# A change to a kernel

A Trainium2 kernel in raw Bass. Each change is traced through the code before it is run; then its result is given, and at the end why.

## The inputs

From the reference program:

~~~python
kernel_name = 'mk_flamingo_gated_d4_seqx_r8_a0c88b'
~~~

The reference program's inputs, by name, type and shape:

~~~text
x: float32 [8, 256, 128]
ctx_1024: float32 [8, 256, 128]
g_xattn: float32 [4]
g_ffn: float32 [4]
L0_xattn_random_features: float32 [8, 32]
L0_ffn_W_qkv: float32 [128, 384]
L0_ffn_b_qkv: float32 [384]
L0_ffn_W_gate: float32 [128, 8]
L0_ffn_b_gate: float32 [8]
L0_ffn_W_experts: float32 [8, 128, 128]
L0_ffn_b_experts: float32 [8, 128]
L1_xattn_Wq: float32 [128, 512]
L1_xattn_Wkv: float32 [128, 1024]
L1_xattn_Wout: float32 [512, 128]
L1_xattn_bout: float32 [128]
L1_ffn_w_router: float32 [128, 8]
L1_ffn_fc1_w: float32 [8, 128, 256]
L1_ffn_fc2_w: float32 [8, 128, 128]
L1_ffn_gate_w: float32 [128, 256]
L1_ffn_up_w: float32 [128, 256]
L1_ffn_down_w: float32 [256, 128]
L2_xattn_Wq: float32 [128, 128]
L2_xattn_bq: float32 [128]
L2_xattn_Wk: float32 [128, 128]
L2_xattn_bk: float32 [128]
L2_xattn_Wv: float32 [128, 128]
L2_xattn_bv: float32 [128]
L2_xattn_Wo: float32 [128, 128]
L2_xattn_bo: float32 [128]
L2_ffn_shared_w1: float32 [128, 512]
L2_ffn_shared_b1: float32 [512]
L2_ffn_shared_w2: float32 [512, 128]
L2_ffn_shared_b2: float32 [128]
L2_ffn_router_w: float32 [128, 8]
L2_ffn_router_b: float32 [8]
L2_ffn_exp_w1: float32 [8, 128, 512]
L2_ffn_exp_b1: float32 [8, 512]
L2_ffn_exp_w2: float32 [8, 512, 128]
L2_ffn_exp_b2: float32 [8, 128]
L3_xattn_Wq: float32 [128, 128]
L3_xattn_bq: float32 [128]
L3_xattn_Wk: float32 [128, 128]
L3_xattn_bk: float32 [128]
L3_xattn_Wv: float32 [128, 128]
L3_xattn_bv: float32 [128]
L3_xattn_Wo: float32 [128, 128]
L3_xattn_bo: float32 [128]
L3_ffn_sim_matrix: float32 [128, 16]
L3_ffn_gates: float32 [16]
L3_ffn_q_proj: float32 [16, 128, 128]
L3_ffn_k_proj: float32 [16, 128, 128]
L3_ffn_v_proj: float32 [16, 128, 128]
L3_ffn_o_proj: float32 [16, 128, 128]
~~~

## The kernel

This version passes the check below. Parts that the changes do not touch are left out, as marked.

~~~python
from contextlib import ExitStack
import numpy as np
import concourse.bass as bass
from concourse import mybir
F32, BF16 = mybir.dt.float32, mybir.dt.bfloat16
ACT = mybir.ActivationFunctionType
ALU = mybir.AluOpType
AX = mybir.AxisListType
NB, T, D = 8, 256, 128
P = 128
NT = T // P
H, HD = 16, 8
# ... lines 13 to 21 left out
RF_SCALE = float(D) ** -0.25
# ... lines 23 to 61 left out
        self.sem, self.n = sem, 0
# ... lines 63 to 88 left out
    def sem(self, name):
        if name not in self.sems:
            s = self.ctx.enter_context(self.nc.semaphore(name))
            self.first = s.num if self.first is None else min(self.first, s.num)
            self.last = s.num if self.last is None else max(self.last, s.num)
            self.sems[name] = s
        return self.sems[name]
# ... lines 96 to 107 left out
    def at(self, s, lag, r):
        u, rest = divmod(s - self.first - r, self.rounds)
        return u - lag if s >= self.first and rest == 0 and 0 <= u - lag < self.count else -1
    def close(self, s):
        return s - self.closing_from if s >= self.closing_from else -1
class TopSelect(Units):
# ... lines 114 to 173 left out
    def copy_pT(self, act, u):
# ... lines 175 to 177 left out
        self.k.nc.scalar.activation(self.pT[:, u % 2, :, :], self.banks[2][:, :], ACT.Copy).then_inc(self.pT_copied, 1)
class LayerNorm:
    def __init__(self, k, side, tag, x, bank):
        self.k, self.x, self.bank = k, x, bank
# ... lines 182 to 198 left out
    def pool(self, pool):
        pool.wait_ge(self.var_ready, 1)
        self.k.nc.gpsimd.tensor_tensor(self.rstd[:, :], self.var[:, :], self.k.half[:, 0:NT],
# ... lines 202 to 206 left out
    def act(self, act):
        act.wait_ge(self.turned, NT)
        self.k.nc.scalar.activation(self.yT[:, :], self.bank[:, 0:T], ACT.Copy).then_inc(self.yT_ready, 1)
class Performer(Units):
# ... lines 211 to 213 left out
        self.k, self.x, self.ctxT, self.ctx_tok, self.banks, self.load = k, x, ctxT, ctx_tok, banks, load
# ... lines 215 to 277 left out
    def act(self, act, s):
        nc, b = self.k.nc, self.banks
        if s == 1:
            self.ln.act(act)
            for half in range(2):
                act.wait_ge(self.proj_ready, 2 * half + 2)
                nc.scalar.activation(self.kf[:, 2 * half:2 * half + 2, :], b[2 + half][:, :], ACT.Exp, bias=self.k.kbias[:, 0:1],
                                     scale=RF_SCALE).then_inc(self.exp_ready, 1)
        if s == 2:
            for half in range(2):
                act.wait_ge(self.proj_ready, NG + 2 * half + 2)
                nc.scalar.activation(self.qf[:, 2 * half:2 * half + 2, :], b[half][:, :], ACT.Exp,
                                     scale=RF_SCALE).then_inc(self.exp_ready, 1)
        u = self.at(s, 1, 0)
        if u >= 0:
# ... lines 293 to 295 left out
            nc.scalar.activation(self.a[u % 4], b[u % 2][:, 0:3 * P], ACT.Copy).then_inc(self.a_copied, 1)
        u = self.at(s, 3, 0)
        if u >= 0 and u % HG == HG - 1:
            g = u // HG
            act.wait_ge(self.pv_done, 2 * g + 2)
            nc.scalar.activation(self.oT[:, g, :], b[2][:, (g % 2) * T:(g % 2 + 1) * T], ACT.Copy).then_inc(self.oT_copied, 1)
# ... lines 302 to 307 left out
    def pool(self, pool, s):
# ... lines 309 to 315 left out
        if s == 2:
            for half in range(2):
                pool.wait_ge(self.exp_ready, half + 1)
                v = self.kf[:, 2 * half:2 * half + 2, :]
# ... lines 320 to 352 left out
class HeadAttention(TopSelect):
# ... lines 354 to 356 left out
        self.k, self.x, self.banks, self.topk, self.layer, self.gate = k, x, banks, topk, layer, gate
# ... lines 358 to 437 left out
    def copy_pT(self, act, u):
# ... lines 439 to 441 left out
        self.k.nc.scalar.activation(self.pT[u % 4], self.banks[2][:, :].rearrange("p (k t) -> p k t", k=NT),
                                    ACT.Copy).then_inc(self.pT_copied, 1)
# ... lines 444 to 469 left out
    def act(self, act, s):
# ... lines 471 to 473 left out
        for what in self.projected(s):
            act.wait_ge(self.proj, self.order.index(what) + 1)
            if what == "v":
                e = nc.scalar.activation(self.v[:, :, :, 0:HD], b[3][:, 0:NT * D].rearrange("p (j h d) -> p j h d", j=NT, d=HD),
                                         ACT.Copy)
            elif what == "k":
                e = nc.scalar.activation(self.kT, b[2][:, 0:T], ACT.Identity, bias=self.k.w[f"bk{L}"])
            else:
                e = nc.scalar.activation(self.qT, b[0][:, 0:T], ACT.Identity, bias=self.k.bq_scaled[f"bq{L}"][:, :], scale=HD ** -0.5)
# ... lines 483 to 493 left out
        if u >= 0 and u % HG == HG - 1:
            g = u // HG
            act.wait_ge(self.pv_done, 2 * g + 2)
            nc.scalar.activation(self.oT[:, g, :], b[3][:, (g % 2) * T:(g % 2 + 1) * T], ACT.Copy).then_inc(self.oT_copied, 1)
        if self.close(s) == 3:
            act.wait_ge(self.o_turned, 1)
            nc.scalar.activation(self.otT[:, :], b[2][:, 0:T], ACT.Copy).then_inc(self.otT_ready, 1)
# ... lines 501 to 539 left out
class PlainHeads(Units):
    RING = 4
    def __init__(self, k, side, layer, x, ctxT, banks, tag, gate=None, router=None, before=None):
        self.name = f"heads{layer}"
        self.k, self.x, self.banks, self.layer, self.gate = k, x, banks, layer, gate
        self.before = before
# ... lines 546 to 668 left out
    def act(self, act, s):
# ... lines 670 to 672 left out
        for what in self.projected(s):
            act.wait_ge(self.proj, self.order.index(what) + 1)
            if what == "v":
                e = nc.scalar.activation(self.v[:, :, :, 0:HD], b[1][:, 0:NT * D].rearrange("p (j h d) -> p j h d", j=NT, d=HD),
                                         ACT.Copy)
            elif what == "k":
                e = nc.scalar.activation(self.kT, b[2][:, 0:T], ACT.Identity, bias=self.k.w[f"bk{L}"])
            else:
                e = nc.scalar.activation(self.qT, b[3][:, 0:T], ACT.Identity, bias=self.k.bq_scaled[f"bq{L}"][:, :], scale=HD ** -0.5)
# ... lines 682 to 696 left out
        if u >= 0:
# ... lines 698 to 700 left out
            nc.scalar.activation(self.pT[u % 4], b[2][:, :].rearrange("p (k t) -> p k t", k=NT), ACT.Copy).then_inc(self.pT_copied, 1)
        u = self.at(s, 3, 0)
        if u >= 0 and u % HG == HG - 1:
            g = u // HG
            act.wait_ge(self.pv_done, 2 * g + 2)
            nc.scalar.activation(self.oT[:, g, :], b[3][:, (g % 2) * T:(g % 2 + 1) * T], ACT.Copy).then_inc(self.oT_copied, 1)
        if self.close(s) == 3:
            act.wait_ge(self.o_turned, 1)
            nc.scalar.activation(self.otT[:, :], b[2][:, 0:T], ACT.Copy).then_inc(self.otT_ready, 1)
# ... lines 710 to 747 left out
class WideAttention(TopSelect):
# ... lines 749 to 751 left out
        self.k, self.x, self.ctxT, self.banks, self.gate = k, x, ctxT, banks, gate
# ... lines 753 to 830 left out
    def act(self, act, s):
        nc, b = self.k.nc, self.banks
        if s == 0:
            for half in range(2):
                act.wait_ge(self.proj, 2 * half + 2)
                nc.scalar.activation(self.kT[:, 2 * half:2 * half + 2, :], b[2 + half][:, :], ACT.Copy).then_inc(self.proj_copied, 1)
        if s == 1:
            self.ln.act(act)
            for j in range(NT):
                act.wait_ge(self.proj, 4 + j + 1)
                nc.scalar.activation(self.v[:, j, :, 0:HD1], b[2 + j][:, :].rearrange("p (h d) -> p h d", d=HD1),
                                     ACT.Copy).then_inc(self.proj_copied, 1)
        if s == 2:
            for half in range(2):
                act.wait_ge(self.proj, 6 + 2 * half + 2)
                nc.scalar.activation(self.qT[:, 2 * half:2 * half + 2, :], b[2 * half][:, :], ACT.Copy,
                                     scale=HD1 ** -0.5).then_inc(self.proj_copied, 1)
# ... lines 848 to 857 left out
        if u >= 0:
            act.wait_ge(self.rden_ready, u + 1)
            for j in range(NT):
                e = nc.scalar.activation(self.o[:, j, u * HD1:(u + 1) * HD1], b[3][:, j * (HD1 + 1):j * (HD1 + 1) + HD1],
                                         ACT.Copy, scale=self.rden[:, u, j:j + 1])
            e.then_inc(self.o_ready, 1)
        if self.close(s) == 0:
            for j in range(NT):
                act.wait_ge(self.back, j + 1)
                nc.scalar.activation(self.otT[:, j, :, :], b[2 * j][:, :], ACT.Copy).then_inc(self.otT_ready, 1)
# ... lines 868 to 895 left out
class Router:
    def __init__(self, k, side, tag, kind, lhsT, weight, bias, bank, t_bank):
        self.k, self.kind, self.lhsT, self.weight, self.bias, self.bank, self.t_bank = k, kind, lhsT, weight, bias, bank, t_bank
# ... lines 899 to 926 left out
    def act_turn(self, act):
        act.wait_ge(self.turned, 1)
        self.k.nc.scalar.activation(self.combT[:, :], self.t_bank[:, 0:T], ACT.Copy).then_inc(self.combT_ready, 1)
# ... lines 930 to 967 left out
class LinearExperts(Units):
    PART = 4
    def __init__(self, k, side, x, out, att, banks, gate, before):
        self.name = "linear"
        self.k, self.x, self.out, self.att, self.banks, self.gate, self.before = k, x, out, att, banks, gate, before
# ... lines 973 to 976 left out
        self.y_ps, self.bias_ps, self.acc_ready = k.sem(n + "y_ps"), k.sem(n + "bias_ps"), k.sem(n + "acc")
        self.parts = E8 // self.PART
        self.units(2, NT * self.parts, 1, 0, 1)
    def products(self, pe, u):
        j, part = divmod(u, self.parts)
        self.k.nc.tensor.matmul(self.banks[2 + part][:, :], self.yT[:, j * P:(j + 1) * P],
                                self.k.w["exp0"][:, part * 512:(part + 1) * 512], start=True, stop=True).then_inc(self.y_ps, 1)
    def pe(self, pe, s):
        nc, w, b = self.k.nc, self.k.w, self.banks
        if s == 0:
            self.att.pe_back(pe)
            for u in range(self.parts):
                self.products(pe, u)
        if s == 2:
            pe.wait_ge(self.att.o_ready, NT)
            for j in range(NT):
                mm = nc.tensor.matmul(b[0][:, j * D:(j + 1) * D], self.rt.combT[:, j * P:(j + 1) * P], w["bias0"],
                                      start=True, stop=True)
            mm.then_inc(self.bias_ps, 1)
        u = self.at(s, 1, 0) + self.parts
        if self.parts <= u < self.count:
            pe.wait_ge(self.acc_ready, self.PART * (u - self.parts + 1))
            self.products(pe, u)
    def act(self, act, s):
        pass
    def pool(self, pool, s):
        pass
    def dve(self, dve, s):
        nc = self.k.nc
        if s == 1:
            self.att.dve_normalise(dve)
        u = self.at(s, 0, 0)
        if u >= 0:
            j, part = divmod(u, self.parts)
            if u == 0:
                dve.wait_ge(self.att.o_ready, NT)
            dve.wait_ge(self.y_ps, u + 1)
            for i in range(self.PART):
                e = self.PART * part + i
                if u > 0 or i > 0:
                    dve.wait_ge(self.acc_ready, self.PART * u + i)
                first = self.att.o if e == 0 else self.acc
                nc.vector.scalar_tensor_tensor(out=self.acc[:, j, :], in0=self.banks[2 + part][:, i * D:(i + 1) * D],
                                               scalar=self.rt.comb[:, j, e:e + 1], in1=first[:, j, :], op0=ALU.mult,
                                               op1=ALU.add).then_inc(self.acc_ready, 1)
        if self.close(s) == 0:
            dve.wait_ge(self.acc_ready, E8 * NT)
            dve.wait_ge(self.bias_ps, 1)
            self.chain.link(dve, nc.vector.tensor_tensor(
                self.acc[:, :, :], self.acc[:, :, :], self.banks[0][:, 0:NT * D].rearrange("p (j d) -> p j d", j=NT), ALU.add))
            if self.before is not None:
                dve.wait_ge(self.before.stored, 16)
            self.chain.link(dve, nc.vector.scalar_tensor_tensor(out=self.out[:, :, :], in0=self.acc[:, :, :],
                                                                scalar=self.k.tg[:, self.gate:self.gate + 1], in1=self.x[:, :, :],
                                                                op0=ALU.mult, op1=ALU.add))
class WeightedSum:
    def __init__(self, k, side, tag, comb):
        self.k, self.comb = k, comb
        self.acc, self.part = k.sb(f"moe_acc{side}", [P, NT, D]), k.sb(f"moe_part{side}", [P, 2, NT, D])
        n = f"sum{side}{tag}_"
        self.taken, self.added = k.sem(n + "taken"), k.sem(n + "added")
    def act_first(self, y):
        self.k.nc.scalar.activation(self.acc[:, :, :], y, ACT.Copy).then_inc(self.taken, 1)
    def act_expert(self, act, e, y):
        if e >= 2:
            act.wait_ge(self.added, e - 1)
        for j in range(NT):
            ins = self.k.nc.scalar.activation(self.part[:, e % 2, j, :], y[:, j * D:(j + 1) * D], ACT.Copy,
                                              scale=self.comb[:, j, e:e + 1])
        ins.then_inc(self.taken, 1)
    def pool_expert(self, pool, e):
        pool.wait_ge(self.taken, e + 2)
        if e >= 1:
            pool.wait_ge(self.added, e)
        self.k.nc.gpsimd.tensor_tensor(self.acc[:, :, :], self.acc[:, :, :], self.part[:, e % 2, :, :],
                                       ALU.add).then_inc(self.added, 1)
class GatedExperts(Units):
    def __init__(self, k, side, x, banks, gate):
        self.name = "gated"
        self.k, self.x, self.banks, self.gate = k, x, banks, gate
        self.ln = LayerNorm(k, side, "a", x, banks[0])
        self.rt = Router(k, side, "a", "top", self.ln.yT, "router1", None, banks[2], banks[3])
        buf = Workspace(k, side)
        self.th, self.hT = buf.p[:, 0, :, :], buf.p[:, 1, :, :]
        self.sum = WeightedSum(k, side, "a", self.rt.comb)
# ... lines 1062 to 1068 stand in the diff
        pe.wait_ge(self.hT_ready, self.N)
        pe.wait_ge(self.sum.taken, E8 + 1)
    def pe(self, pe, s):
        nc, w, b = self.k.nc, self.k.w, self.banks
        if s == 1:
            self.ln.pe(pe)
        if s == 2:
            pe.wait_ge(self.ln.yT_ready, 1)
            self.rt.pe_logits(pe)
        u = self.at(s, 0, 0)
        if u >= 0:
            if u >= 2:
                pe.wait_ge(self.hT_ready, u - 1)
            if u < 2:
                pw, gw = w["gate_w"][:, u * D:(u + 1) * D], w["up_w"][:, u * D:(u + 1) * D]
            else:
                pw, gw = (w["fc1"][:, (2 * (u - 2) + i) * D:(2 * (u - 2) + i + 1) * D] for i in range(2))
            nc.tensor.matmul(b[u % 2][:, 0:T], pw, self.ln.yT[:, :], start=True, stop=True)
            nc.tensor.matmul(b[u % 2][:, T:2 * T], gw, self.ln.yT[:, :], start=True, stop=True).then_inc(self.h_ps, 1)
        if s == 5:
            self.rt.pe_turn(pe)
        u = self.at(s, 2, 0)
        if u == 1:
            pe.wait_ge(self.rt.combT_ready, 1)
            pe.wait_ge(self.hT_ready, 2)
            for j in range(NT):
                for c in range(2):
                    mm = nc.tensor.matmul(b[2][:, j * D:(j + 1) * D], self.hT[:, c, j * P:(j + 1) * P],
                                          w["down_w"][:, c * D:(c + 1) * D], start=(c == 0), stop=(c == 1))
            mm.then_inc(self.y_ps, 1)
        if u >= 2:
            pe.wait_ge(self.hT_ready, u + 1)
            if u >= 3:
                pe.wait_ge(self.sum.taken, u - 2)
            for j in range(NT):
                mm = nc.tensor.matmul(b[3 - u % 2][:, j * D:(j + 1) * D], self.hT[:, u % 2, j * P:(j + 1) * P],
                                      w["fc2"][:, (u - 2) * D:(u - 1) * D], start=True, stop=True)
            mm.then_inc(self.y_ps, 1)
    def act(self, act, s):
        nc = self.k.nc
        if s == 1:
            self.ln.act(act)
        if s == 3:
            self.rt.act_exp(act)
        if s == 5:
            self.rt.act_turn(act)
        u = self.at(s, 0, 0)
        if u >= 0:
# ... lines 1117 to 1122 stand in the diff
            act.wait_ge(self.y_ps, 1)
            self.sum.act_first(self.banks[2][:, 0:NT * D])
        if u >= 2:
            act.wait_ge(self.y_ps, u)
            self.sum.act_expert(act, u - 2, self.banks[3 - u % 2])
# ... lines 1128 to 1133 stand in the diff
    def dve(self, dve, s):
        nc, b = self.k.nc, self.banks
        if s == 0:
            self.ln.dve_stats(dve)
        if s == 1:
            self.ln.dve_scale(dve)
        if s == 3:
            self.rt.dve_max(dve)
        if s == 4:
# ... lines 1143 to 1157 stand in the diff
                                                                scalar=self.k.tg[:, self.gate:self.gate + 1], in1=self.x[:, :, :],
                                                                op0=ALU.mult, op1=ALU.add))
class GeluExperts(Units):
    def __init__(self, k, side, x, banks, gate, weights):
        self.name = "gelu"
        self.weights = weights
        self.k, self.x, self.banks, self.gate = k, x, banks, gate
        self.ln = LayerNorm(k, side, "c", x, banks[0])
        self.rt = Router(k, side, "b", "renorm", self.ln.yT, "router2", "br2", banks[2], banks[3])
        buf = Workspace(k, side)
        self.hT = [buf.kT, buf.qT]
        self.sum = WeightedSum(k, side, "b", self.rt.comb)
        n = f"gelu{side}_"
        self.chain = Chain(k.sem(n + "dve"))
        self.h_ps, self.hT_ready, self.y_ps = k.sem(n + "h_ps"), k.sem(n + "hT"), k.sem(n + "y_ps")
        self.N = 1 + E8
        self.units(3, self.N, 2, 4, 1)
    def pe(self, pe, s):
        nc, w, b = self.k.nc, self.k.w, self.banks
        if s == 1:
            self.ln.pe(pe)
        if s == 2:
            pe.wait_ge(self.ln.yT_ready, 1)
            self.rt.pe_logits(pe)
        u = self.at(s, 0, 0)
        if u >= 0:
            if u == 0 and self.weights is not None:
                pe.wait_ge(self.weights, 16)
            for c in range(FF2):
                if u >= 1 and c % 2 == 0:
                    pe.wait_ge(self.hT_ready, FF2 * (u - 1) + c + 2)
                mm = nc.tensor.matmul(b[c // 2][:, (c % 2) * T:(c % 2 + 1) * T], w["w1"][:, (u * FF2 + c) * 128:(u * FF2 + c + 1) * 128],
                                      self.ln.yT[:, :], start=True, stop=True)
                if c % 2 == 1:
                    mm.then_inc(self.h_ps, 1)
        if s == 5:
            self.rt.pe_turn(pe)
        u = self.at(s, 1, 1)
        if u >= 0:
            if u == 0:
                pe.wait_ge(self.rt.combT_ready, 1)
            if u >= 2:
                pe.wait_ge(self.sum.taken, u - 1)
            pe.wait_ge(self.hT_ready, FF2 * (u + 1))
            for j in range(NT):
                out = b[2 + u % 2][:, j * D:(j + 1) * D]
                if u == 0:
                    nc.tensor.matmul(out, self.rt.combT[:, j * P:(j + 1) * P], w["bias2"], start=True, stop=False)
                for c in range(FF2):
                    mm = nc.tensor.matmul(out, self.hT[u % 2][:, c, j * P:(j + 1) * P],
                                          w["w2"][:, (u * FF2 + c) * 128:(u * FF2 + c + 1) * 128],
                                          start=(u > 0 and c == 0), stop=(c == FF2 - 1))
            mm.then_inc(self.y_ps, 1)
    def act(self, act, s):
        nc = self.k.nc
        if s == 1:
            self.ln.act(act)
        if s == 3:
            self.rt.act_exp(act)
        if s == 5:
            self.rt.act_turn(act)
        u = self.at(s, 0, 0)
        if u >= 0:
            for c in range(FF2):
                act.wait_ge(self.h_ps, 2 * u + c // 2 + 1)
                if u >= 2 and c == 0:
                    act.wait_ge(self.y_ps, u - 1)
                nc.scalar.activation(self.hT[u % 2][:, c, :], self.banks[c // 2][:, (c % 2) * T:(c % 2 + 1) * T], ACT.Gelu,
                                     bias=self.k.w["b1"][:, u * FF2 + c:u * FF2 + c + 1]).then_inc(self.hT_ready, 1)
        u = self.at(s, 2, 0)
        if u == 0:
            act.wait_ge(self.y_ps, 1)
            self.sum.act_first(self.banks[2][:, 0:NT * D])
        if u >= 1:
            act.wait_ge(self.y_ps, u + 1)
            self.sum.act_expert(act, u - 1, self.banks[2 + u % 2])
    def pool(self, pool, s):
        if s == 0:
            self.ln.pool(pool)
        u = self.at(s, 2, 1)
# ... lines 1238 to 1254 left out
class MixedAttention(Units):
# ... lines 1256 to 1258 left out
        self.k, self.x, self.batch, self.bank, self.gate, self.weights = k, x, batch, bank, gate, weights
# ... lines 1260 to 1363 left out
    def act(self, act, s):
# ... lines 1365 to 1376 left out
        if s == 5:
            act.wait_ge(self.turned, 1)
            nc.scalar.activation(self.wT[:, :], b[:, 0:T], ACT.Copy).then_inc(self.wT_ready, 1)
        i = self.at(s, 0, 0)
        if i >= 0:
            act.wait_ge(self.wb_ps, i + 1)
            nc.scalar.activation(self.wb[:, 2 * i:2 * i + 2, :], b[:, :], ACT.Copy).then_inc(self.wb_ready, 1)
        if self.after_z(s) == self.PAIRS - 1:
            act.wait_ge(self.qkv_ps, 1)
            nc.scalar.activation(self.qT, b[:, 0:T], ACT.Copy, scale=D ** -0.5).then_inc(self.qkv_copied, 1)
            nc.scalar.activation(self.kT, b[:, T:2 * T], ACT.Copy).then_inc(self.qkv_copied, 1)
        c = self.close(s)
        if c == 0:
            act.wait_ge(self.qkv_ps, 2)
            nc.scalar.activation(self.v[:, :, :], b[:, 0:NT * D], ACT.Copy).then_inc(self.qkv_copied, 1)
# ... lines 1392 to 1396 left out
        if c == 4:
            act.wait_ge(self.pT_ps, 1)
            nc.scalar.activation(self.pT, b[:, :].rearrange("p (k t) -> p k t", k=NT), ACT.Copy).then_inc(self.pT_copied, 1)
        if c == 5:
            act.wait_ge(self.o_ps, 1)
            nc.scalar.activation(self.oT, b[:, 0:T], ACT.Copy).then_inc(self.o_copied, 1)
# ... lines 1403 to 1405 left out
    def pool(self, pool, s):
# ... lines 1407 to 1409 left out
        if s == 2:
            pool.wait_ge(self.rn_in, 1)
            nc.gpsimd.tensor_tensor(self.rn[:, :], self.ssq[:, :], self.k.half[:, 0:NT], ALU.pow).then_inc(self.rn_ready, 1)
# ... lines 1413 to 1546 left out
    assert order is None or [order.count(letter) for letter in "QPM"] == [len(lane) for lane in lanes + [[]]][0:3]
# ... lines 1548 to 1576 left out
def flamingo(nc, dram):
    with ExitStack() as ctx:
# ... lines 1579 to 1595 left out
        at = 0
# ... lines 1597 to 1608 left out
        k.half, k.tg, k.kbias = k.sb("minus_half", [P, E16]), k.sb("tanh_g", [P, 8]), k.sb("k_stab", [P, 1])
# ... lines 1610 to 1615 left out
        th = k.sb("setup_tanh", [P, E16])
# ... lines 1617 to 1628 left out
        with nc.Block() as block:
# ... lines 1630 to 1638 left out
            def _(pool):
                nc.gpsimd.memset(k.half[:, :], -0.5).then_inc(preset, 1)
# ... lines 1641 to 1651 left out
                nc.gpsimd.tensor_tensor(simn[:, :], simsq[:, :], k.half[:, :], ALU.pow).then_inc(simn_ready, 1)
            @block.vector
            def _(dve):
# ... lines 1655 to 1670 left out
                v.tensor_scalar(k.sig[:, :], th[:, :], 0.5, 0.5, ALU.mult, ALU.add)
# ... lines 1672 to 1686 left out
            def _(act):
                act.wait_ge(weights_in["const"], 16)
                nc.scalar.activation(k.ident16[:, :], k.w["ident"], ACT.Copy)
                nc.scalar.activation(k.part_rows16[:, :], k.w["part_rows"], ACT.Copy)
# ... lines 1691 to 1693 left out
                nc.scalar.activation(th[:, :], k.psum[3][:, 0:E16], ACT.Tanh, scale=0.5).then_inc(gates_th, 1)
# ... lines 1695 to 1778 left out
~~~

## The check

Each version is built for the chip and then run in the instruction-level simulator with its race detector on. The run must end, and the outputs must be finite and agree with the reference within bounds. A version can fail by a data race, a semaphore race, a deadlock, NaN or inf, wrong values, a read of memory that it has not written, or a refusal by the build. The simulator fills memory that was never written with NaN and refuses most reads of bytes that still belong to an earlier tile.

## Change 1, to the kernel above

~~~diff
--- before.py
+++ after.py
@@ -1062,7 +1062,7 @@
         n = f"moe{side}_"
         self.chain = Chain(k.sem(n + "dve"))
         self.h_ps, self.th_ready, self.u_ready = k.sem(n + "h_ps"), k.sem(n + "th"), k.sem(n + "u")
-        self.hT_ready, self.y_ps = k.sem(n + "hT"), k.sem(n + "y_ps")
+        self.hT_ready, self.y_ps, self.half_ready = k.sem(n + "hT"), k.sem(n + "y_ps"), k.sem(n + "half")
         self.N = 2 + E8
         self.units(3, self.N, 1, 3, 1)
     def wait_banks(self, pe):
@@ -1117,6 +1117,8 @@
             act.wait_ge(self.h_ps, u + 1)
             if u >= 2:
                 act.wait_ge(self.hT_ready, u - 1)
+                act.wait_ge(self.y_ps, u - 2 if u > 3 else 1)
+            nc.scalar.activation(self.hT[:, u % 2, :], self.banks[u % 2][:, T:2 * T], ACT.Copy, scale=0.5).then_inc(self.half_ready, 1)
             nc.scalar.activation(self.th[:, u % 2, :], self.banks[u % 2][:, 0:T], ACT.Tanh, scale=0.5).then_inc(self.th_ready, 1)
         u = self.at(s, 2, 0)
         if u == 1:
@@ -1128,6 +1130,12 @@
     def pool(self, pool, s):
         if s == 0:
             self.ln.pool(pool)
+        u = self.at(s, 1, 0)
+        if u >= 0:
+            pool.wait_ge(self.half_ready, u + 1)
+            pool.wait_ge(self.u_ready, u + 1)
+            hT = self.hT[:, u % 2, :]
+            self.k.nc.gpsimd.tensor_tensor(hT, hT, self.th[:, u % 2, :], ALU.mult).then_inc(self.hT_ready, 1)
         u = self.at(s, 3, 0)
         if u >= 2:
             self.sum.pool_expert(pool, u - 2)
@@ -1143,15 +1151,11 @@
             self.rt.dve_choose(dve)
         u = self.at(s, 1, 0)
         if u >= 0:
+            dve.wait_ge(self.half_ready, u + 1)
             dve.wait_ge(self.th_ready, u + 1)
             th = self.th[:, u % 2, :]
             nc.vector.scalar_tensor_tensor(out=th, in0=th, scalar=1.0, in1=b[u % 2][:, 0:T], op0=ALU.add,
                                            op1=ALU.mult).then_inc(self.u_ready, 1)
-            dve.wait_ge(self.u_ready, u + 1)
-            if u >= 2:
-                dve.wait_ge(self.y_ps, u - 2 if u > 3 else 1)
-            nc.vector.scalar_tensor_tensor(out=self.hT[:, u % 2, :], in0=th, scalar=0.5, in1=b[u % 2][:, T:2 * T],
-                                           op0=ALU.mult, op1=ALU.mult).then_inc(self.hT_ready, 1)
         if self.close(s) == 0:
             dve.wait_ge(self.sum.added, E8)
             self.chain.link(dve, nc.vector.scalar_tensor_tensor(out=self.x[:, :, :], in0=self.sum.acc[:, :, :],
~~~

### Trace

1. The hunks, all in `GatedExperts`.
- Hunk 1: adds semaphore `half_ready` ("moe{side}_half").
- Hunk 2 (ScalarE, `at(s, 0, 0)`): adds a wait on `y_ps` for u >= 2, and a Copy with scale 0.5 from `banks[u % 2][:, T:2 * T]` into `hT[:, u % 2, :]`, incrementing `half_ready`, ahead of the Tanh.
- Hunk 3 (GpSimd, `at(s, 1, 0)`): waits on `half_ready` and `u_ready`, computes `hT * th` in place, increments `hT_ready`.
- Hunk 4 (VectorE): adds a wait on `half_ready`; removes the second `scalar_tensor_tensor` with its waits on `u_ready` and `y_ps`.

2. Values. With p = `b[:, 0:T]` and g = `b[:, T:2 * T]`, the old code gave ((th + 1)·p · 0.5) · g. The new code gives (0.5·g) · ((th + 1)·p), the same product. The dtype of `buf.p` is left out. If it is bf16, 0.5·g is rounded once more before the product, an error of the same size as the rounding `hT` already had.

3. Operands. The GpSimd operands `hT` and `th` are both slices of `buf.p`, from `Workspace`, so no PSUM bank reaches GpSimd. Both have shape `[:, u % 2, :]`, and `th` is filled from T columns, as `hT` is. ScalarE reads PSUM and writes SBUF, which is legal. One more semaphore is small growth, and the total cannot be formed from the printed lines.

4. Schedule. `LinearExperts` calls `units(2, NT * self.parts, 1, 0, 1)`, where the second argument is the count; the body of `units` is left out. The names in `at` are first, count, rounds. For `units(3, self.N, 1, 3, 1)` that reads first = 3, count = N, rounds = 1, and `GeluExperts` with `at(s, 1, 1)` and a third argument of 2 agrees. The slices `w["exp0"][:, part * 512:...]` with PART = 4 and the name E8 give E8 = 8, so N = 10. Lag 0 handles u = s − 3, lag 1 u = s − 4, lag 2 u = s − 5, lag 3 u = s − 6.

5. The `y_ps` counts. TensorE increments `y_ps` to 1 at u == 1 (`down_w`, reading both `hT` slots), and to u for u >= 2 (`fc2`, reading slot u % 2). Does the Copy into `hT[:, u % 2]` overwrite a slot TensorE still reads? u = 2 and u = 3 wait for `y_ps >= 1`, which covers the `down_w` reads of slots 0 and 1. u = 4 waits for 2, the `fc2` of unit 2 on slot 0. u = 9 waits for 7, the `fc2` of unit 7 on slot 1. The increment sits on the last matmul of the group, and the Trainium skill, "TensorE: Matmul & The Clock Gate", states that matmuls start and end in program order. The write is covered.

6. GpSimd's earlier access to the slots. For u >= 2, `act.wait_ge(self.hT_ready, u - 1)` means GpSimd finished unit u − 2, which wrote `hT[:, u % 2]` and read `th[:, u % 2]`. Both the Copy and the Tanh stand behind that wait. VectorE's write of `th` for unit u − 2 precedes it through `pool.wait_ge(self.u_ready, u + 1)`. For u = 0 and 1, the first writer of `hT` is now ScalarE instead of VectorE. VectorE's old write followed `th_ready`, that is ScalarE's Tanh behind `h_ps >= u + 1`. The earlier owners of `buf.p` and the hand-over between stages are left out; the Copy sits behind the same `h_ps` wait as the Tanh into the neighbouring slice.

7. Bank conflicts. The Trainium skill, "PSUM — Partial Sum Buffer", states that two engines on one bank and quadrant collide, reads against reads included. ScalarE reads bank u % 2 twice for unit u. VectorE's read waits for `half_ready >= u + 1` and `th_ready >= u + 1`, so both ScalarE reads are complete. ScalarE's next read of that bank, unit u + 2, waits for `hT_ready >= u + 1`, which follows `u_ready >= u + 1`, VectorE's completed read. TensorE's rewrite at unit u + 2 waits for the same count, `pe.wait_ge(self.hT_ready, u - 1)`, which also follows `half_ready` and, through `u_ready`, `th_ready`. For u = 2: bank 0, `hT_ready >= 1`, GpSimd unit 0, after Copy 0, Tanh 0 and VectorE unit 0. No pair is left open.

8. GpSimd's reads and neighbours. It reads `hT` after `half_ready >= u + 1` and `th` after `u_ready >= u + 1`. Its neighbour `pool_expert` touches `acc` and `part`, not `buf.p`. Unit u + 2 on the same slot follows `half_ready >= u + 3`, whose Copy waited for `hT_ready >= u + 1`, so the same-engine pair is ordered by semaphore. TensorE reads `hT` after `hT_ready >= 2` (u == 1) or `u + 1`.

9. Cycles. Queue order per step: TensorE does h(s − 3), then y(s − 5). ScalarE does Copy and Tanh(s − 3), then first or expert(s − 5). GpSimd does product(s − 4), then `pool_expert` for u = s − 6.
- s = 5: ScalarE issues `act_turn`, then unit 2 waits for `y_ps >= 1`, which TensorE posts only in step 6. Before that TensorE does h(2) (needs `hT_ready >= 1`), `pe_turn`, h(3) (needs `hT_ready >= 2`), then `down_w` (needs `combT_ready >= 1`, `hT_ready >= 2`). `combT_ready` comes from `act_turn`, which stands before unit 2 on ScalarE. `hT_ready >= 2` needs only units 0 and 1 of ScalarE, VectorE and GpSimd, none of which waits on `y_ps`. The wait is met.
- `pe_turn` follows `dve_choose` (s = 4), which stands before VectorE unit 0.
- s = 6: unit 3 needs `h_ps >= 4`, `hT_ready >= 2`, `y_ps >= 1`, all met; `act_first` follows.
- s = 7: unit 4 needs `h_ps >= 5`, `hT_ready >= 3` (product 2, step 6) and `y_ps >= 2`. TensorE does h(4), then y(2), needing `hT_ready >= 3` and no `taken`.
- s = 8: unit 5 needs `y_ps >= 3`; y(3) needs `hT_ready >= 4` and `taken >= 1` (step 6). GpSimd does product 4, then expert 0 with `taken >= 2`, from step 7.
- s = 12: unit 9 needs `y_ps >= 7`; y(7) needs `hT_ready >= 8` (step 11) and `taken >= 5`, reached in step 10. `act_expert` e = 5 needs `added >= 4`, from GpSimd's expert 3 in step 11.

Each wait points to an earlier step or to an unblocked instruction.

10. Counts. `half_ready`, `u_ready` and `hT_ready` each have one incrementing engine and reach 10 = N, matching `pe.wait_ge(self.hT_ready, self.N)` in `wait_banks`. Through steps 7 and 8 that count still covers all reads of banks 0 and 1. `k.sem` folds the new semaphore into the `first`/`last` range; how the range is cleared is left out.

11. Weighing. No data race, cycle or illegal operand was found in the printed lines. The riskiest new access is ScalarE's early write of `hT[:, u % 2, :]`, closed by `act.wait_ge(self.y_ps, u - 2 if u > 3 else 1)` together with the `hT_ready` wait. The residual risks are the semaphore total and the first writes into `buf.p`. The version is expected to pass.

Verdict before the run: it passes the check (chance of passing: 84 in 100).

### Result

The version passed the check.

## Why change 1 passed

A near version failed with a data race:

~~~text
PsumBankConflict: PSUM bank conflict (core 0): DVE READ(bank0) and the earlier Activation READ(bank0) both use PSUM bank 0, partitions 0-31, and nothing orders them: the earlier instruction is Activation instruction #247 and engine DVE is only synchronized with Activation instructions through #246.
Prior Instruction I-3382 : ACT Activation out=[dt.float32@att_pP_set+512:[[1024, 128], [1, 256]]] in=[dt.float32@bank0_set+256:[[512, 128], [1, 256]], 0, 0.5, 0] func=ActivationFunctionType.Copy  update:S[moeP_half]++1
[cut]
~~~

From that version to this one:

~~~diff
--- before.py
+++ after.py
@@ -1118,8 +1118,7 @@
             if u >= 2:
                 act.wait_ge(self.hT_ready, u - 1)
-            nc.scalar.activation(self.th[:, u % 2, :], self.banks[u % 2][:, 0:T], ACT.Tanh, scale=0.5).then_inc(self.th_ready, 1)
-            if u >= 2:
                 act.wait_ge(self.y_ps, u - 2 if u > 3 else 1)
             nc.scalar.activation(self.hT[:, u % 2, :], self.banks[u % 2][:, T:2 * T], ACT.Copy, scale=0.5).then_inc(self.half_ready, 1)
+            nc.scalar.activation(self.th[:, u % 2, :], self.banks[u % 2][:, 0:T], ACT.Tanh, scale=0.5).then_inc(self.th_ready, 1)
         u = self.at(s, 2, 0)
         if u == 1:
@@ -1153,4 +1152,5 @@
         u = self.at(s, 1, 0)
         if u >= 0:
+            dve.wait_ge(self.half_ready, u + 1)
             dve.wait_ge(self.th_ready, u + 1)
             th = self.th[:, u % 2, :]
~~~

The tightest place is PSUM bank `u % 2`, which the change makes ScalarE read twice per unit (Copy of `T:2 * T`, Tanh of `0:T`) beside VectorE's read of `b[u % 2][:, 0:T]`. The rule comes from the Trainium skill, "PSUM — Partial Sum Buffer": two engines on one bank and quadrant collide, reads against reads included, even on disjoint columns. The message reports such a pair: a read against a read on bank 0, partitions 0-31, with nothing ordering them.

In the near version the Tanh stood first and the Copy second, and VectorE waited only on `th_ready`. The Copy could still be reading bank 0 when VectorE began. The message names that pair: the `Copy` from `bank0_set+256` that updates `moeP_half`, Activation instruction #247, against a DVE read synchronized only through #246.

This version puts the Copy before the Tanh and adds `dve.wait_ge(self.half_ready, u + 1)` ahead of the `th_ready` wait, so VectorE starts after both ScalarE reads have completed. Either edit without the other: not run.

The other new hazard, the Copy overwriting `hT[:, u % 2, :]` under TensorE's reads, is closed by `act.wait_ge(self.y_ps, u - 2 if u > 3 else 1)`. The pass is a simulator result; a chip run is not run.

The trace in hindsight. Step 7 decided it: it named the two ScalarE reads, VectorE's read and both waits, the pair in the near version's message. Step 11 ranked the `hT` write as riskiest; the near run failed on the bank read.

Step 9 says "`taken >= 5`, reached in step 10". `act_first` gives 1 at s = 6 and expert e runs at s = e + 7, so 5 is reached at s = 10; the count holds.

Step 4 inferred the arguments of `units` and E8 = 8 from left-out lines. The pass settles, for the simulator, the semaphore total and the first writes into `buf.p`; the message shows that buffer as float32, so step 2's bf16 doubt falls.

To carry over. When a change gives ScalarE a second read of a PSUM bank that VectorE also reads, check that VectorE's waits cover the completion of every ScalarE read of that bank that does not itself wait for VectorE's read, including reads of columns VectorE does not use.
